# Reordering the second layer norm inside the hand-placed schedule of a fused Mamba and MoE layer

A Trainium2 kernel in Tile, reviewed for correctness before it was run.

## The reference

~~~python
import numpy as np
import jax
import jax.numpy as jnp
def _softmax(x, axis=-1):
    return jax.nn.softmax(x, axis=axis)
def _gelu(x):
    return jax.nn.gelu(x, approximate=True)
def _silu(x):
    return jax.nn.silu(x)
def _sigmoid(x):
    return jax.nn.sigmoid(x)
def _layernorm(x, axis=-1, eps=1e-05):
    m = jnp.mean(x, axis=axis, keepdims=True)
    v = jnp.var(x, axis=axis, keepdims=True)
    return (x - m) / jnp.sqrt(v + eps)
def _scatter_add(tgt, idx, src, axis=0):
    return tgt.at[idx].add(src)
def _segment_sum(src, seg, n):
    return jax.ops.segment_sum(src, seg, n)
kernel_name = 'mk_seq_preln_d1_jaxref_r8_923712'
def setup_inputs(seed: int=0):
    np.random.seed(seed)
    _w = jnp.asarray
    def _L0_attn_setup():
        import jax, jax.numpy as jnp
        import numpy as np
        D_MODEL = 128
        D_STATE = 16
        D_CONV = 4
        EXPAND = 2
        D_INNER = EXPAND * D_MODEL
        DT_RANK = (D_MODEL + 15) // 16
        BATCH = 2
        SEQLEN = 256
        key = jax.random.key(seed)
        ks = jax.random.split(key, 8)
        s = lambda k, shape, scale: jax.random.normal(k, shape, dtype=jnp.float32) * scale
        return {'x': s(ks[0], (BATCH, SEQLEN, D_MODEL), 1.0), 'W_in': s(ks[1], (D_MODEL, 2 * D_INNER), D_MODEL ** (-0.5)), 'conv_w': s(ks[2], (D_INNER, 1, D_CONV), 0.3), 'conv_b': jnp.zeros((D_INNER,), dtype=jnp.float32), 'W_x': s(ks[3], (D_INNER, DT_RANK + 2 * D_STATE), D_INNER ** (-0.5)), 'W_dt': s(ks[4], (DT_RANK, D_INNER), 2.0 * DT_RANK ** (-0.5)), 'b_dt': s(ks[5], (D_INNER,), 0.1), 'A_log': jnp.log(jnp.tile(jnp.arange(1, D_STATE + 1, dtype=jnp.float32), (D_INNER, 1))), 'D': jnp.ones((D_INNER,), dtype=jnp.float32), 'W_out': s(ks[6], (D_INNER, D_MODEL), D_INNER ** (-0.5))}
    _L0_attn_in = _L0_attn_setup()
    def _L0_ffn_setup():
        import jax, jax.numpy as jnp
        import numpy as np
        B, T, C = (4, 256, 128)
        E, FF, TOPK = (8, 256, 2)
        key = jax.random.key(seed)
        k1, k2, k3, k4 = jax.random.split(key, 4)
        s_in = 1.0 / np.sqrt(C)
        s_ff = 1.0 / np.sqrt(FF)
        return {'x': jax.random.normal(k1, (B, T, C), dtype=jnp.float32), 'gate_w': jax.random.normal(k2, (E, C), dtype=jnp.float32) * s_in, 'w1': jax.random.normal(k3, (E, FF, C), dtype=jnp.float32) * s_in, 'w2': jax.random.normal(k4, (E, C, FF), dtype=jnp.float32) * s_ff}
    _L0_ffn_in = _L0_ffn_setup()
    _d = {'L0_attn_x': _L0_attn_in['x'], 'L0_attn_W_in': _L0_attn_in['W_in'], 'L0_attn_conv_w': _L0_attn_in['conv_w'], 'L0_attn_conv_b': _L0_attn_in['conv_b'], 'L0_attn_W_x': _L0_attn_in['W_x'], 'L0_attn_W_dt': _L0_attn_in['W_dt'], 'L0_attn_b_dt': _L0_attn_in['b_dt'], 'L0_attn_A_log': _L0_attn_in['A_log'], 'L0_attn_D': _L0_attn_in['D'], 'L0_attn_W_out': _L0_attn_in['W_out'], 'L0_ffn_gate_w': _L0_ffn_in['gate_w'], 'L0_ffn_w1': _L0_ffn_in['w1'], 'L0_ffn_w2': _L0_ffn_in['w2']}
    _x0 = _d['L0_attn_x']
    _d['L0_attn_x'] = jax.random.normal(jax.random.fold_in(jax.random.key(seed), 1), (32, 256, 128), dtype=_x0.dtype)
    del _x0
    return _d
def reference(L0_attn_x, L0_attn_W_in, L0_attn_conv_w, L0_attn_conv_b, L0_attn_W_x, L0_attn_W_dt, L0_attn_b_dt, L0_attn_A_log, L0_attn_D, L0_attn_W_out, L0_ffn_gate_w, L0_ffn_w1, L0_ffn_w2):
    def _L0_attn_ref(x, W_in, conv_w, conv_b, W_x, W_dt, b_dt, A_log, D, W_out):
        import jax, jax.numpy as jnp
        import numpy as np
        D_MODEL = 128
        D_STATE = 16
        D_CONV = 4
        EXPAND = 2
        D_INNER = EXPAND * D_MODEL
        DT_RANK = (D_MODEL + 15) // 16
        BATCH = 2
        SEQLEN = 256
        dt_rank = W_dt.shape[0]
        d_state = A_log.shape[1]
        Bsz, L, _ = x.shape
        d_inner = conv_w.shape[0]
        xr = x @ W_in
        xi, res = jnp.split(xr, 2, axis=-1)
        xc = jax.lax.conv_general_dilated(xi.transpose(0, 2, 1), conv_w, window_strides=(1,), padding=[(conv_w.shape[-1] - 1, 0)], feature_group_count=d_inner) + conv_b[None, :, None]
        u = jax.nn.silu(xc.transpose(0, 2, 1))
        dbc = u @ W_x
        delta_r = dbc[..., :dt_rank]
        Bm = dbc[..., dt_rank:dt_rank + d_state]
        Cm = dbc[..., dt_rank + d_state:]
        delta = jax.nn.softplus(delta_r @ W_dt + b_dt)
        A = -jnp.exp(A_log)
        deltaA = jnp.exp(delta[..., None] * A)
        dBu = delta[..., None] * Bm[:, :, None, :] * u[..., None]
        def step(h, inp):
            dA_t, dBu_t, C_t = inp
            h = dA_t * h + dBu_t
            y_t = jnp.einsum('bdn,bn->bd', h, C_t)
            return (h, y_t)
        h0 = jnp.zeros((Bsz, d_inner, d_state), dtype=x.dtype)
        _, ys = jax.lax.scan(step, h0, (deltaA.transpose(1, 0, 2, 3), dBu.transpose(1, 0, 2, 3), Cm.transpose(1, 0, 2)))
        y = ys.transpose(1, 0, 2) + u * D
        y = y * jax.nn.silu(res)
        return y @ W_out
    def _L0_ffn_ref(x, gate_w, w1, w2):
        import jax, jax.numpy as jnp
        import numpy as np
        B, T, C = (4, 256, 128)
        E, FF, TOPK = (8, 256, 2)
        Bq, Tq, Cq = x.shape
        x_flat = x.reshape(-1, Cq)
        N = x_flat.shape[0]
        scores = x_flat @ gate_w.T
        topk_scores, topk_idx = jax.lax.top_k(scores, TOPK)
        topk_probs = jax.nn.softmax(topk_scores, axis=-1)
        cw = jnp.zeros((N, E), dtype=x_flat.dtype).at[jnp.arange(N)[:, None], topk_idx].add(topk_probs)
        y = jnp.zeros_like(x_flat)
        for e in range(E):
            h = jax.nn.silu(x_flat @ w1[e].T) @ w2[e].T
            y = y + cw[:, e:e + 1] * h
        return y.reshape(Bq, Tq, Cq)
    x = L0_attn_x
    x = x + _L0_attn_ref(_layernorm(x, axis=-1), L0_attn_W_in, L0_attn_conv_w, L0_attn_conv_b, L0_attn_W_x, L0_attn_W_dt, L0_attn_b_dt, L0_attn_A_log, L0_attn_D, L0_attn_W_out)
    x = x + _L0_ffn_ref(_layernorm(x, axis=-1), L0_ffn_gate_w, L0_ffn_w1, L0_ffn_w2)
    return x
_drawn_inputs = setup_inputs
def setup_inputs(seed=0):
    import zlib
    import numpy as np
    out = dict(_drawn_inputs(seed))
    spreads = {'L0_attn_conv_b': (0.0, 0.1), 'L0_attn_D': (1.0, 0.2)}
    factors = {'L0_attn_b_dt': 3.332}
    for name, (base, spread) in spreads.items():
        noise = np.random.default_rng([zlib.crc32(name.encode()), seed]).standard_normal(out[name].shape)
        drawn = base * np.exp(spread * noise) if base else spread * noise
        out[name] = jnp.asarray(drawn.astype(out[name].dtype))
    for name, factor in factors.items():
        out[name] = (out[name] * factor).astype(out[name].dtype)
    return out
~~~

## The kernel before

This version deadlocked:

~~~text
DeadlockException: Deadlock detected!
Tile mr_a2_614 (needed by I-615, InstTensorScalarPtr from kernel.py::228) is waiting for a slot of tag 'mr' of pool 'pw' (bufs=2); all of that tag's slots are held by mr_a0_175, mr_a1_291.
Tile rb_0_15_646 (needed by I-647, InstDMACopy from kernel.py::419) is waiting for a slot of tag 'rb' of pool 'pw' (bufs=4); all of that tag's slots are held by rb_0_12_546, rb_0_13_588, rb_0_14_624, rb_0_4_346.
If the tiles on a line above must be live at the same time, raise bufs= for their tag or give some of them another tag.
  line 722, in kernel: with tile.TileContext(nc) as tc:
~~~

~~~python
from contextlib import ExitStack
import concourse.bass as bass
import concourse.tile as tile
from concourse import mybir
from concourse.masks import make_identity
from concourse._compat import with_exitstack
F32 = mybir.dt.float32
F32R = mybir.dt.float32r
AF = mybir.ActivationFunctionType
ALU = mybir.AluOpType
AX = mybir.AxisListType
P = 128
BPT = 2
L = 256
TOK = BPT * L
Q = TOK // P
DI = 256
DC = DI // P
NS = 16
NP = NS // 2
RK = 8
KC = 4
PADL = 4
E = 8
FF = 256
FC = FF // P
EPS = 1e-5
STEPS = DC * NP
TINY = 1.1754943508222875e-38
HR = 64
DT0 = 2 * NS
ONE = DT0 + 3 * RK
EXP_SET = "natural_log_exp_and_others"
NDA = 9
NB = 4
NC_ = 4
NH = 3
NHS = 8
ON_ACT = (0, 1, 2, 6, 7)
TIMES = {
    "ldx": -26.0, "st1": -23.3, "rs1": -22.6, "mr1": -21.7, "ap1": -21.6, "tr1": -15.6,
    "hi1": -15.5, "lo1": -14.9, "cv0": -13.6, "cv1": -12.6, "u0": -11.2, "u1": -11.1,
    "wx": -11.0, "sb": -10.5, "bcd": -10.4, "rh": -9.6, "rl": -9.3, "gp0": -8.6, "gp1": -8.4,
    "gs0": -8.3, "gs1": -8.0, "zz": -7.0, "ab0": -6.7, "ab1": -6.6, "ex": -5.2, "ep": -5.0,
    "kk": -4.5, "ln": -4.3, "lk": -4.2, "de0": -3.2, "de1": -3.0,
    "dk0": -2.0, "dk1": -1.8, "dk2": -1.0, "dk3": -0.8, "dk4": 0.0, "dk5": 0.2, "dk6": 1.0,
    "dk7": 1.2, "dk8": 2.3, "dk9": 3.0, "dk10": 3.2, "dk11": 4.0, "dk12": 4.7, "dk13": 12.0,
    "dk14": 13.0, "dk15": 13.2,
    "du0": 0.05, "du1": 8.05, "ud0": 0.6, "ud1": 8.6, "yz0": 9.2, "yz1": 17.2, "yt0": 9.8,
    "yt1": 17.7, "ye0": 10.0, "ye1": 17.9,
    "ldr": 14.0, "op": 18.4, "x2": 19.2, "st2": 19.4, "rs2": 19.7, "mr2": 20.2, "ap2": 20.1,
    "tr2": 20.9, "hi2": 21.0, "lo2": 21.5, "gt": 22.0, "sc": 22.4, "r0": 22.6, "r1": 23.4,
    "r2": 23.8, "r3": 24.4, "r4": 24.6, "rx": 27.0, "rw": 27.6, "sto": 35.0,
}
IN_AT = (21.6, 22.5, 23.5, 24.3, 24.7, 25.3, 25.7, 26.1)
OUT_AT = (26.9, 27.9, 28.6, 29.6, 30.6, 31.6, 32.6, 33.6)
for _e in range(E):
    for _f in range(FC):
        TIMES[f"wi{_e}{_f}"] = IN_AT[_e] + 0.1 * _f
        TIMES[f"si{_e}{_f}"] = IN_AT[_e] + 0.2 + 0.1 * _f
    TIMES[f"wo{_e}"] = OUT_AT[_e]
    TIMES[f"as{_e}"] = TIMES[f"ad{_e}"] = max(OUT_AT[_e] + 0.6, 27.7)
    TIMES[f"aa{_e}"] = max(OUT_AT[_e] + 0.9, 28.0)
for _k in range(STEPS):
    TIMES[f"in{_k}"] = _k + 0.1
    TIMES[f"sc{_k}"] = _k + 0.55
    TIMES[f"cm{_k}"] = _k + 0.6
    TIMES[f"ys{_k}"] = _k + 2.0
    TIMES[f"rb{_k}"] = max(_k - NB, -4) + 0.6 if _k < NP else _k - NB + 0.6
    TIMES[f"rc{_k}"] = max(_k - NC_, -4) + 1.6 if _k < NP else _k - NC_ + 1.6
@with_exitstack
def mamba_moe_kernel(
    ctx: ExitStack,
    tc: tile.TileContext,
    x: bass.AP,
    w_in: bass.AP,
    conv_w: bass.AP,
    conv_b: bass.AP,
    w_x: bass.AP,
    w_dt: bass.AP,
    b_dt: bass.AP,
    a_log: bass.AP,
    d_skip: bass.AP,
    w_out: bass.AP,
    gate_t: bass.AP,
    w1_t: bass.AP,
    w2_t: bass.AP,
    marks: bass.AP,
    out: bass.AP,
):
    nc = tc.nc
    NT = x.shape[0] // TOK
    PSUM = bass.MemoryType.PSUM
    DRAM = bass.MemoryType.DRAM
    cp = ctx.enter_context(tc.tile_pool(name="const", bufs=1))
    pw = ctx.enter_context(tc.tile_pool(name="pw", bufs=2))
    ps_y = ctx.enter_context(tc.tile_pool(name="ps_y", bufs=1, space=PSUM))
    ps_u = ctx.enter_context(tc.tile_pool(name="ps_u", bufs=1, space=PSUM))
    ps_d = ctx.enter_context(tc.tile_pool(name="ps_d", bufs=1, space=PSUM))
    ps_w = ctx.enter_context(tc.tile_pool(name="ps_w", bufs=4, space=PSUM))
    dram = ctx.enter_context(tc.tile_pool(name="dram", bufs=2, space=DRAM))
    xq = x.rearrange("(n q p) d -> n p q d", q=Q, p=P)
    oq = out.rearrange("(n q p) d -> n p q d", q=Q, p=P)
    ident = cp.tile([P, P], F32, name="ident")
    cb_sb = cp.tile([P, DC], F32, name="cb_sb")
    wx_sb = cp.tile([P, DC, HR], F32, name="wx_sb")
    marks_sb = cp.tile([P, 3], F32, name="marks_sb")
    a_sb = cp.tile([P, DC, NS], F32, name="a_sb")
    dsk_sb = cp.tile([P, DC], F32, name="dsk_sb")
    mhalf = cp.tile([P, Q], F32, name="mhalf")
    thr = cp.tile([P, E, E], F32, name="thr")
    wo_sb = cp.tile([P, DC, P], F32, name="wo_sb")
    w2_sb = cp.tile([P, E, FC, P], F32, name="w2_sb")
    wc_r = [cp.tile([P, KC, DI], F32R, name=f"wc_r{k}") for k in range(2)]
    wr_r = [cp.tile([P, DI], F32R, name=f"wr_r{k}") for k in range(2)]
    w1_r = [cp.tile([P, E, FF], F32R, name=f"w1_r{k}") for k in range(2)]
    gt_r = [cp.tile([P, E], F32R, name=f"gt_r{k}") for k in range(2)]
    wdt_r = cp.tile([P, BPT, DI], F32R, name="wdt_r")
    xt1_r = [cp.tile([P, BPT, PADL + L], F32R, name=f"xt1_r{k}") for k in range(2)]
    da_bufs = [cp.tile([P, 2, BPT, L], F32, name=f"da_{k}") for k in range(NDA)]
    PARTS = ((0, 1), (1, 0), (0, 0))
    def split(parts, src):
        nc.vector.tensor_copy(parts[0], src)
        nc.vector.tensor_tensor(parts[1], src, parts[0].bitcast(F32), ALU.subtract)
    def flat(t):
        return t.rearrange("p a b -> p (a b)")
    def psw(name):
        return ps_w.tile([P, TOK], F32, tag="w", name=name)
    def big(name):
        return pw.tile([P, DC, TOK], F32, tag="hs", name=name, bufs=NHS)
    st = {i: {} for i in range(NT)}
    def load_x(i, what):
        t = st[i]["x"] = pw.tile([P, Q, P], F32, tag="x", name=f"x{what}_{i}", bufs=2)
        nc.sync.dma_start(out=t, in_=xq[i])
    def setup_first():
        load_x(0, "a")
        w_in_sb = big("w_in")[:, 0, :]
        nc.sync.dma_start(out=w_in_sb, in_=w_in)
        cwb = big("cwb").rearrange("p c (k d) -> p (c k) d", d=DI)
        nc.scalar.dma_start(out=cwb, in_=conv_w.unsqueeze(0).to_broadcast([P, KC, DI]))
        nc.scalar.dma_start(out=cb_sb, in_=conv_b)
        nc.scalar.dma_start(out=marks_sb, in_=marks)
        nc.gpsimd.memset(wx_sb, 0.0)
        wx_v = w_x.rearrange("(c p) n -> p c n", p=P)
        nc.sync.dma_start(out=wx_sb[:, :, :DT0], in_=wx_v[:, :, RK:])
        for r in range(3):
            nc.sync.dma_start(
                out=wx_sb[:, :, DT0 + r * RK : DT0 + (r + 1) * RK], in_=wx_v[:, :, :RK]
            )
        wdt = big("wdt").rearrange("p c (s d) -> p (c s) d", d=DI)[:, :BPT, :]
        nc.gpsimd.memset(wdt, 0.0)
        for s in range(BPT):
            for r in range(3):
                o = s * HR + DT0 + r * RK
                nc.sync.dma_start(out=wdt[o : o + RK, s, :], in_=w_dt)
            for r in range(2):
                o = s * HR + ONE + r
                nc.sync.dma_start(out=wdt[o : o + 1, s, :], in_=b_dt)
        al = pw.tile([P, DC, NS], F32, tag="sm0", name="al", bufs=1)
        nc.scalar.dma_start(out=al, in_=a_log)
        nc.scalar.dma_start(out=dsk_sb, in_=d_skip)
        nc.gpsimd.memset(mhalf, -0.5)
        make_identity(nc, ident)
        for t in xt1_r:
            nc.gpsimd.memset(t.bitcast(F32)[:, :, :PADL], 0.0)
        for t in da_bufs:
            nc.gpsimd.memset(t[:, :, :, 0:1], 0.0)
        nc.vector.tensor_mul(
            cwb, cwb, w_in_sb[:, :DI].unsqueeze(1).to_broadcast([P, KC, DI])
        )
        split(wc_r, cwb)
        split(wr_r, w_in_sb[:, DI:])
        wdt_h = big("wdt_h").rearrange("p c (s d) -> p (c s) d", d=DI)[:, :BPT, :].bitcast(F32R)
        nc.vector.tensor_copy(wdt_h, wdt)
        nc.vector.scalar_tensor_tensor(
            wdt_r, wdt_h.bitcast(F32), marks_sb[:, 2:3], wdt, ALU.mult, ALU.add
        )
        nc.scalar.activation(a_sb, al, AF.Exp)
        nc.vector.tensor_scalar_mul(a_sb, a_sb, -1.0)
    def setup_rest():
        nc.sync.dma_start(out=wo_sb, in_=w_out.rearrange("(c p) m -> p c m", p=P))
        gt = pw.tile([P, E], F32, tag="sm0", name="gt", bufs=1)
        nc.sync.dma_start(out=gt, in_=gate_t)
        split(gt_r, gt)
        for hf in range(2):
            w1h = big(f"w1h{hf}").rearrange("p c (e f) -> p (c e) f", f=FF)
            es = slice(hf * E // 2, (hf + 1) * E // 2)
            nc.sync.dma_start(out=w1h, in_=w1_t[:, es, :])
            split([t[:, es, :] for t in w1_r], w1h)
        nc.sync.dma_start(out=w2_sb, in_=w2_t)
        nc.gpsimd.memset(thr, -TINY)
        nc.gpsimd.affine_select(
            out=thr,
            in_=thr,
            compare_op=ALU.is_gt,
            fill=0.0,
            base=0,
            pattern=[[1, E], [-1, E]],
            channel_multiplier=0,
        )
    pieces = {}
    def piece(name, *args):
        def add(fn):
            pieces[name] = lambda i: fn(i, *args)
            return fn
        return add
    table = [None]
    def need(which):
        if which == "exp" and table[0] != "exp":
            nc.scalar.preload_act_table_set(EXP_SET)
        table[0] = which
    def ln_stats(i, src, what):
        d = st[i]
        sta = pw.tile([P, Q, 6], F32, tag="st", name=f"st_{what}{i}")
        mv = d["mv"] = pw.tile([P, Q, 2], F32, tag="mv", name=f"mv_{what}{i}")
        for q in range(Q):
            nc.vector.bn_stats(sta[:, q, :], src[:, q, :])
        for q in range(Q):
            nc.vector.bn_aggr(mv[:, q, :], sta[:, q, :])
        ve = d["ve"] = pw.tile([P, Q], F32, tag="ve", name=f"ve_{what}{i}")
        nc.vector.tensor_scalar_add(ve, mv[:, :, 1], EPS)
    def ln_rs(i, what):
        rs = st[i]["rs"] = pw.tile([P, Q], F32, tag="rs", name=f"rs_{what}{i}")
        nc.gpsimd.tensor_tensor(rs, st[i]["ve"], mhalf, ALU.pow)
    def ln_mr(i, what):
        d = st[i]
        mr = d["mr"] = pw.tile([P, Q], F32, tag="mr", name=f"mr_{what}{i}")
        nc.vector.scalar_tensor_tensor(mr, d["mv"][:, :, 0], -1.0, d["rs"], ALU.mult, ALU.mult)
    def ln_apply(i, src, what):
        d = st[i]
        xn = d["xn"] = pw.tile([P, Q, P], F32, tag="xn", name=f"xn_{what}{i}", bufs=1)
        for q in range(Q):
            nc.scalar.activation(
                xn[:, q, :],
                src[:, q, :],
                AF.Identity,
                bias=d["mr"][:, q : q + 1],
                scale=d["rs"][:, q : q + 1],
            )
    def transposes(dst, src):
        for q in range(Q):
            nc.tensor.transpose(dst[:, q * P : (q + 1) * P], src[:, q, :], ident)
    @piece("ldx")
    def _(i):
        if i > 0:
            load_x(i, "a")
    @piece("st1")
    def _(i):
        ln_stats(i, st[i]["x"], "a")
    @piece("rs1")
    def _(i):
        ln_rs(i, "a")
    @piece("mr1")
    def _(i):
        ln_mr(i, "a")
    @piece("ap1")
    def _(i):
        ln_apply(i, st[i]["x"], "a")
    @piece("tr1")
    def _(i):
        pt = st[i]["pt"] = psw(f"pt_a{i}")
        transposes(pt, st[i]["xn"])
    @piece("hi1")
    def _(i):
        v = st[i]["pt"].rearrange("p (s t) -> p s t", s=BPT)
        nc.scalar.copy(xt1_r[0][:, :, PADL:], v)
    @piece("lo1")
    def _(i):
        v = st[i]["pt"].rearrange("p (s t) -> p s t", s=BPT)
        nc.vector.tensor_tensor(
            xt1_r[1][:, :, PADL:], v, xt1_r[0].bitcast(F32)[:, :, PADL:], ALU.subtract
        )
    @piece("cv0", 0)
    @piece("cv1", 1)
    def _(i, c):
        pc = st[i]["pc", c] = psw(f"pc_{i}_{c}")
        pcv = pc.rearrange("p (s t) -> p s t", s=BPT)
        o = PADL - KC + 1
        k = 0
        for a, b in PARTS:
            for j in range(KC):
                nc.tensor.matmul(
                    pcv,
                    wc_r[a][:, j, c * P : (c + 1) * P],
                    xt1_r[b][:, :, o + j : o + j + L],
                    start=(k == 0),
                    stop=(k == 3 * KC - 1),
                )
                k += 1
    @piece("u0", 0)
    @piece("u1", 1)
    def _(i, c):
        need("silu")
        u = st[i]["u", c] = pw.tile([P, TOK], F32, tag="u", name=f"u_{i}_{c}", bufs=3)
        nc.scalar.activation(u, st[i]["pc", c], AF.Silu, bias=cb_sb[:, c : c + 1])
    @piece("wx")
    def _(i):
        d = st[i]
        pd = d["pd"] = psw(f"pd_{i}")
        for c in range(DC):
            for s in range(BPT):
                nc.tensor.matmul(
                    pd[s * HR : (s + 1) * HR, :L],
                    wx_sb[:, c, :],
                    d["u", c][:, s * L : (s + 1) * L],
                    start=(c == 0),
                    stop=(c == DC - 1),
                    skip_group_check=True,
                )
    @piece("sb")
    def _(i):
        s_sb = st[i]["s"] = pw.tile([P, L], F32, tag="s", name=f"s_{i}", bufs=1)
        nc.scalar.activation(s_sb, st[i]["pd"][:, :L], AF.Identity, bias=marks_sb[:, 0:1])
    @piece("bcd")
    def _(i):
        bc = st[i]["bc"] = dram.tile([DT0, TOK], F32, tag="bc", name=f"bc_{i}")
        for s in range(BPT):
            nc.sync.dma_start(
                out=bc[:, s * L : (s + 1) * L], in_=st[i]["s"][s * HR : s * HR + DT0, :]
            )
    @piece("rh")
    def _(i):
        rh = st[i]["rh"] = pw.tile([P, L], F32R, tag="rh", name=f"rh_{i}", bufs=1)
        nc.scalar.copy(rh, st[i]["s"])
    @piece("rl")
    def _(i):
        d = st[i]
        r = d["r"] = pw.tile([P, L], F32R, tag="r", name=f"r_{i}", bufs=1)
        nc.vector.scalar_tensor_tensor(
            r, d["rh"].bitcast(F32), marks_sb[:, 1:2], d["s"], ALU.mult, ALU.add
        )
    @piece("gp0", 0)
    @piece("gp1", 1)
    def _(i, s):
        pg = st[i]["pg", s] = psw(f"pg_{i}_{s}").rearrange("p (h d) -> p h d", h=L // P)
        for hf in range(L // P):
            for k, (a, b) in enumerate(PARTS):
                nc.tensor.matmul(
                    pg[:, hf, :],
                    xt1_r[a][:, s, PADL + hf * P : PADL + (hf + 1) * P],
                    wr_r[b],
                    start=(k == 0),
                    stop=(k == 2),
                )
    @piece("gs0", 0)
    @piece("gs1", 1)
    def _(i, s):
        need("silu")
        d = st[i]
        if s == 0:
            d["g"] = pw.tile([P, Q, DI], F32, tag="g", name=f"g_{i}")
        nc.scalar.activation(
            d["g"][:, s * (L // P) : (s + 1) * (L // P), :], d["pg", s], AF.Silu
        )
    @piece("zz")
    def _(i):
        d = st[i]
        for s in range(BPT):
            z = d["z", s] = psw(f"pz_{i}_{s}").rearrange("p (c t) -> p c t", c=DC)
            for c in range(DC):
                nc.tensor.matmul(
                    z[:, c, :], wdt_r[:, s, c * P : (c + 1) * P], d["r"], start=True, stop=True
                )
    @piece("ab0", 0)
    @piece("ab1", 1)
    def _(i, s):
        d = st[i]
        if s == 0:
            d["t"] = pw.tile([P, DC, TOK], F32, tag="t", name=f"t_{i}", bufs=1)
        nc.scalar.activation(d["t"][:, :, s * L : (s + 1) * L], d["z", s], AF.Abs)
    @piece("ex")
    def _(i):
        need("exp")
        nc.scalar.activation(st[i]["t"], st[i]["t"], AF.Exp, scale=-1.0)
    @piece("ep")
    def _(i):
        de = st[i]["de"] = pw.tile([P, DC, TOK], F32, tag="de", name=f"de_{i}")
        nc.scalar.activation(de, st[i]["t"], AF.Identity, bias=1.0)
    @piece("kk")
    def _(i):
        t = st[i]["t"]
        nc.vector.scalar_tensor_tensor(t, st[i]["de"], 1.0, t, ALU.subtract, ALU.subtract)
    @piece("ln")
    def _(i):
        need("exp")
        nc.scalar.activation(st[i]["de"], st[i]["de"], AF.Ln)
    @piece("lk")
    def _(i):
        de = st[i]["de"]
        nc.gpsimd.tensor_tensor(de, de, st[i]["t"], ALU.subtract)
    @piece("de0", 0)
    @piece("de1", 1)
    def _(i, s):
        de = st[i]["de"][:, :, s * L : (s + 1) * L]
        nc.vector.scalar_tensor_tensor(de, st[i]["z", s], 0.0, de, ALU.max, ALU.add)
    def pair(k):
        return k // NP, (k % NP if k < NP else STEPS - 1 - k)
    def da_of(i, k):
        return da_bufs[(i * STEPS + k) % NDA]
    def decays(i, k):
        need("exp")
        c, p = pair(k)
        de = st[i]["de"][:, c, :].rearrange("p (s t) -> p s t", s=BPT)
        for m in range(2):
            n = 2 * p + m
            nc.scalar.activation(
                da_of(i, k)[:, m, :, 1:], de[:, :, 1:], AF.Exp, scale=a_sb[:, c, n : n + 1]
            )
    rows = {}
    def load_rows(i, k, what):
        _, p = pair(k)
        nb, o = (NB, 0) if what == "b" else (NC_, NS)
        back = nb if what == "b" else nb - 1
        if NP <= k < NP + back:
            rows[what, i, k] = rows[what, i, STEPS - 1 - k]
            return
        r = pw.tile([P, 2, TOK], F32, tag=f"r{what}", name=f"r{what}_{i}_{k}", bufs=nb)
        o += 2 * p
        nc.sync.dma_start(
            out=r, in_=st[i]["bc"][o : o + 2, :].unsqueeze(0).to_broadcast([P, 2, TOK])
        )
        rows[what, i, k] = r
    @piece("du0", 0)
    @piece("du1", 1)
    def _(i, c):
        du = st[i]["du"] = ps_u.tile([P, TOK], F32, tag="du", name=f"du_{i}_{c}")
        nc.vector.tensor_mul(du, st[i]["de"][:, c, :], st[i]["u", c])
    def inputs(i, k):
        d = st[i]
        db = d["db"] = ps_d.tile([P, 2, TOK], F32, tag="db", name=f"db_{i}_{k}")
        nc.vector.tensor_mul(
            db, d["du"].unsqueeze(1).to_broadcast([P, 2, TOK]), rows["b", i, k]
        )
    def scan(i, k):
        d = st[i]
        h = d["h", k] = pw.tile([P, 2, TOK], F32, tag="h", name=f"h_{i}_{k}", bufs=NH)
        nc.vector.tensor_tensor_scan(
            flat(h),
            da_of(i, k).rearrange("p a b c -> p (a b c)"),
            flat(d["db"]),
            0.0,
            ALU.mult,
            ALU.add,
        )
    def weigh(i, k):
        h = st[i]["h", k]
        nc.gpsimd.tensor_tensor(h, h, rows["c", i, k], ALU.mult)
    @piece("ud0", 0)
    @piece("ud1", 1)
    def _(i, c):
        ud = st[i]["ud"] = st[i]["u", c]
        nc.scalar.activation(ud, ud, AF.Copy, scale=dsk_sb[:, c : c + 1])
    def onto_y(y, src, first, last):
        for q in range(Q):
            nc.tensor.matmul(
                y[:, q, :],
                src[:, q * P : (q + 1) * P],
                ident,
                is_transpose=True,
                start=(first and q == 0),
                stop=last,
                skip_group_check=True,
            )
    def ysum(i, k):
        d = st[i]
        c, p = pair(k)
        if k % NP == 0:
            d["y"] = ps_y.tile([P, Q, P], F32, tag="y", name=f"y_{i}_{c}")
            onto_y(d["y"], d["ud"], True, False)
        h = d.pop(("h", k))
        for m in range(2):
            onto_y(d["y"], h[:, m, :], False, k % NP == NP - 1 and m == 1)
    for k in range(STEPS):
        piece(f"dk{k}", k)(decays)
        piece(f"rb{k}", k, "b")(load_rows)
        piece(f"rc{k}", k, "c")(load_rows)
        piece(f"in{k}", k)(inputs)
        piece(f"sc{k}", k)(scan)
        piece(f"cm{k}", k)(weigh)
        piece(f"ys{k}", k)(ysum)
    @piece("yz0", 0)
    @piece("yz1", 1)
    def _(i, c):
        d = st[i]
        yz = d["yz"] = d["g"][:, :, c * P : (c + 1) * P]
        nc.vector.tensor_mul(yz, d["y"], yz)
    @piece("yt0", 0)
    @piece("yt1", 1)
    def _(i, c):
        pt = st[i]["pyt", c] = psw(f"pyt_{i}_{c}")
        transposes(pt, st[i]["yz"])
    @piece("ye0", 0)
    @piece("ye1", 1)
    def _(i, c):
        yt = st[i]["yt", c] = pw.tile([P, TOK], F32, tag=f"yt{c}", name=f"yt_{i}_{c}", bufs=1)
        nc.scalar.copy(yt, st[i]["pyt", c])
    @piece("ldr")
    def _(i):
        load_x(i, "c")
    @piece("op")
    def _(i):
        d = st[i]
        po = d["po"] = psw(f"po_{i}").rearrange("p (q d) -> p q d", q=Q)
        for q in range(Q):
            for c in range(DC):
                nc.tensor.matmul(
                    po[:, q, :],
                    d["yt", c][:, q * P : (q + 1) * P],
                    wo_sb[:, c, :],
                    start=(c == 0),
                    stop=(c == DC - 1),
                )
    @piece("x2")
    def _(i):
        d = st[i]
        x2 = d["x2"] = pw.tile([P, Q, P], F32, tag="x2", name=f"x2_{i}", bufs=2)
        nc.vector.tensor_add(x2, d["x"], d["po"])
    @piece("st2")
    def _(i):
        ln_stats(i, st[i]["x2"], "c")
    @piece("rs2")
    def _(i):
        ln_rs(i, "c")
    @piece("mr2")
    def _(i):
        ln_mr(i, "c")
    @piece("ap2")
    def _(i):
        ln_apply(i, st[i]["x2"], "c")
    @piece("tr2")
    def _(i):
        pt = st[i]["pt"] = psw(f"pt_c{i}")
        transposes(pt, st[i]["xn"])
    @piece("hi2")
    def _(i):
        d = st[i]
        d["xt"] = [
            pw.tile([P, TOK], F32R, tag=f"xt{k}", name=f"xt{k}_{i}", bufs=1) for k in range(2)
        ]
        nc.scalar.copy(d["xt"][0], d["pt"])
    @piece("lo2")
    def _(i):
        d = st[i]
        nc.vector.tensor_tensor(d["xt"][1], d["pt"], d["xt"][0].bitcast(F32), ALU.subtract)
    @piece("gt")
    def _(i):
        d = st[i]
        psc = d["psc"] = psw(f"psc_{i}")[:, : Q * E].rearrange("p (q e) -> p q e", q=Q)
        for q in range(Q):
            for k, (a, b) in enumerate(PARTS):
                nc.tensor.matmul(
                    psc[:, q, :],
                    d["xt"][a][:, q * P : (q + 1) * P],
                    gt_r[b],
                    start=(k == 0),
                    stop=(k == 2),
                )
    @piece("sc")
    def _(i):
        s = st[i]["sc"] = pw.tile([P, Q, E], F32, tag="sc", name=f"sc_{i}")
        nc.vector.tensor_copy(s, st[i]["psc"])
    @piece("r0")
    def _(i):
        d = st[i]
        s = d["sc"]
        df = d["df"] = pw.tile([P, Q, E, E], F32, tag="df", name=f"df_{i}", bufs=1)
        nc.gpsimd.tensor_tensor(
            df,
            s.unsqueeze(2).to_broadcast([P, Q, E, E]),
            s.unsqueeze(3).to_broadcast([P, Q, E, E]),
            ALU.subtract,
        )
    @piece("r1")
    def _(i):
        df = st[i]["df"]
        nc.vector.tensor_tensor(df, df, thr.unsqueeze(1).to_broadcast([P, Q, E, E]), ALU.is_gt)
    @piece("r2")
    def _(i):
        rank = st[i]["rank"] = pw.tile([P, Q, E], F32, tag="rank", name=f"rank_{i}")
        nc.vector.tensor_reduce(rank, st[i]["df"], AX.X, ALU.add)
    @piece("r3")
    def _(i):
        mx = st[i]["mx"] = pw.tile([P, Q], F32, tag="mx", name=f"mx_{i}")
        nc.vector.tensor_reduce(mx, st[i]["sc"], AX.X, ALU.max)
    @piece("r4")
    def _(i):
        d = st[i]
        ex = d["ex"] = pw.tile([P, Q, E], F32, tag="ex", name=f"ex_{i}")
        nc.vector.tensor_sub(ex, d["sc"], d["mx"].unsqueeze(2).to_broadcast([P, Q, E]))
    @piece("rx")
    def _(i):
        need("exp")
        nc.scalar.activation(st[i]["ex"], st[i]["ex"], AF.Exp)
    @piece("rw")
    def _(i):
        d = st[i]
        cw = d["cw"] = pw.tile([P, Q, E], F32, tag="cw", name=f"cw_{i}")
        nc.vector.scalar_tensor_tensor(cw, d["rank"], 2.0, d["ex"], ALU.is_lt, ALU.mult)
        sm = pw.tile([P, Q], F32, tag="sm", name=f"sm_{i}")
        nc.vector.tensor_reduce(sm, cw, AX.X, ALU.add)
        nc.vector.reciprocal(sm, sm)
        nc.vector.tensor_mul(cw, cw, sm.unsqueeze(2).to_broadcast([P, Q, E]))
    def moe_in(i, e, f):
        d = st[i]
        pf = d["pf", e, f] = psw(f"pf_{i}_{e}_{f}")
        for k, (a, b) in enumerate(PARTS):
            nc.tensor.matmul(
                pf,
                w1_r[a][:, e, f * P : (f + 1) * P],
                d["xt"][b],
                start=(k == 0),
                stop=(k == 2),
            )
    def moe_silu(i, e, f):
        need("silu")
        d = st[i]
        if f == 0:
            d["hs", e] = big(f"hs_{i}_{e}")
        nc.scalar.activation(d["hs", e][:, f, :], d["pf", e, f], AF.Silu)
    def moe_out(i, e):
        d = st[i]
        hs = d.pop(("hs", e))
        pe = d["pe", e] = psw(f"pe_{i}_{e}").rearrange("p (q d) -> p q d", q=Q)
        for q in range(Q):
            for f in range(FC):
                nc.tensor.matmul(
                    pe[:, q, :],
                    hs[:, f, q * P : (q + 1) * P],
                    w2_sb[:, e, f, :],
                    start=(f == 0),
                    stop=(f == FC - 1),
                )
    def moe_scale(i, e):
        d = st[i]
        so = d["so", e] = pw.tile([P, Q, P], F32, tag="so", name=f"so_{i}_{e}", bufs=1)
        for q in range(Q):
            nc.scalar.activation(
                so[:, q, :], d["pe", e][:, q, :], AF.Copy, scale=d["cw"][:, q, e : e + 1]
            )
    def moe_sum(i, e):
        x2 = st[i]["x2"]
        nc.gpsimd.tensor_tensor(x2, x2, st[i]["so", e], ALU.add)
    def moe_add(i, e):
        d = st[i]
        x2, cw, pe = d["x2"], d["cw"], d["pe", e]
        for q in range(Q):
            nc.vector.scalar_tensor_tensor(
                x2[:, q, :], pe[:, q, :], cw[:, q, e : e + 1], x2[:, q, :], ALU.mult, ALU.add
            )
    for e in range(E):
        for f in range(FC):
            piece(f"wi{e}{f}", e, f)(moe_in)
            piece(f"si{e}{f}", e, f)(moe_silu)
        piece(f"wo{e}", e)(moe_out)
        if e in ON_ACT:
            piece(f"as{e}", e)(moe_scale)
            piece(f"aa{e}", e)(moe_sum)
        else:
            piece(f"ad{e}", e)(moe_add)
    @piece("sto")
    def _(i):
        nc.sync.dma_start(out=oq[i], in_=st[i]["x2"])
        del st[i]
    todo = [(i * STEPS + TIMES[n], i, n) for i in range(NT) for n in pieces]
    with tc.manual_schedule():
        setup_first()
        rest = False
        for t, i, n in sorted(todo):
            if t > -9.0 and not rest:
                setup_rest()
                rest = True
            pieces[n](i)
def kernel(
    L0_attn_x,
    L0_attn_W_in,
    L0_attn_conv_w,
    L0_attn_conv_b,
    L0_attn_W_x,
    L0_attn_W_dt,
    L0_attn_b_dt,
    L0_attn_A_log,
    L0_attn_D,
    L0_attn_W_out,
    L0_ffn_gate_w,
    L0_ffn_w1,
    L0_ffn_w2,
):
    import numpy as np
    import concourse.bacc as bacc
    from concourse.bass_utils import run_bass_kernel_spmd
    def per_channel(a):
        a = np.asarray(a)
        return np.moveaxis(a.reshape((DC, P) + a.shape[1:]), 0, 1)
    marks = np.zeros((BPT, HR, 3), np.float32)
    marks[:, ONE : ONE + 2, 0] = 1.0
    marks[:, DT0 + RK : DT0 + 2 * RK, 1] = -1.0
    marks[:, DT0 + 2 * RK : DT0 + 3 * RK, 2] = -1.0
    marks[:, ONE + 1, 2] = -1.0
    arrays = {
        "x": np.asarray(L0_attn_x).reshape(-1, P),
        "w_in": np.asarray(L0_attn_W_in),
        "conv_w": np.asarray(L0_attn_conv_w).reshape(DI, KC).T,
        "conv_b": per_channel(L0_attn_conv_b),
        "w_x": np.asarray(L0_attn_W_x),
        "w_dt": np.asarray(L0_attn_W_dt),
        "b_dt": np.asarray(L0_attn_b_dt).reshape(1, DI),
        "a_log": per_channel(L0_attn_A_log),
        "d_skip": per_channel(L0_attn_D),
        "w_out": np.asarray(L0_attn_W_out),
        "gate_t": np.asarray(L0_ffn_gate_w).T,
        "w1_t": np.transpose(np.asarray(L0_ffn_w1), (2, 0, 1)),
        "w2_t": np.transpose(np.asarray(L0_ffn_w2).reshape(E, P, FC, P), (3, 0, 2, 1)),
        "marks": marks.reshape(P, 3),
    }
    arrays = {f"in_{k}": np.ascontiguousarray(v) for k, v in arrays.items()}
    nc = bacc.Bacc("TRN2", target_bir_lowering=False, num_devices=1)
    args = [
        nc.dram_tensor(k, v.shape, mybir.dt.from_np(v.dtype), kind="ExternalInput").ap()
        for k, v in arrays.items()
    ]
    o = nc.dram_tensor("out", arrays["in_x"].shape, F32, kind="ExternalOutput").ap()
    with tile.TileContext(nc) as tc:
        mamba_moe_kernel(tc, *args, o)
    r = run_bass_kernel_spmd(nc, [arrays], core_ids=[0])
    return r.results[0]["out"].reshape(np.shape(L0_attn_x))
~~~

## The change

The kernel runs a pre-norm Mamba block and a top-2 MoE over 16 groups of 512 tokens. Every piece of a group has a time in `TIMES`, and the pieces of all groups are emitted in sorted order, 16 units apart, so that three or four groups overlap. The edit sets `mr2` to 20.1 and `ap2` to 20.2, so the second norm computes its bias `-mean*rstd` before the activation that applies it. The `mr` tile of the first norm then ends its life at `ap1`, and two buffers are enough for that tag.

~~~diff
--- before.py
+++ after.py
@@ -47,9 +47,9 @@
     "dk7": 1.2, "dk8": 2.3, "dk9": 3.0, "dk10": 3.2, "dk11": 4.0, "dk12": 4.7, "dk13": 12.0,
     "dk14": 13.0, "dk15": 13.2,
     "du0": 0.05, "du1": 8.05, "ud0": 0.6, "ud1": 8.6, "yz0": 9.2, "yz1": 17.2, "yt0": 9.8,
     "yt1": 17.7, "ye0": 10.0, "ye1": 17.9,
-    "ldr": 14.0, "op": 18.4, "x2": 19.2, "st2": 19.4, "rs2": 19.7, "mr2": 20.2, "ap2": 20.1,
+    "ldr": 14.0, "op": 18.4, "x2": 19.2, "st2": 19.4, "rs2": 19.7, "mr2": 20.1, "ap2": 20.2,
     "tr2": 20.9, "hi2": 21.0, "lo2": 21.5, "gt": 22.0, "sc": 22.4, "r0": 22.6, "r1": 23.4,
     "r2": 23.8, "r3": 24.4, "r4": 24.6, "rx": 27.0, "rw": 27.6, "sto": 35.0,
 }
 IN_AT = (21.6, 22.5, 23.5, 24.3, 24.7, 25.3, 25.7, 26.1)
~~~

## The check

The check is the build for the chip, then a run in the instruction-level simulator with its race detector on. The run must end, and the outputs must be finite and agree with the reference within bounds. The ways it can end:

A. it passes
B. a data race: two accesses to the same memory (SBUF, PSUM or DRAM) that nothing orders, a PSUM bank conflict among them
C. a semaphore race: a wait that different increments can meet, or an increment or clear that is not ordered with a wait and can change what the wait sees
D. deadlock or hang: instructions wait on each other for ever, whether the build finds the cycle, the simulator stops, or the run times out
E. NaN or inf turns up in an output or on the way
F. wrong values: finite, but they differ from the reference by more than the check allows
G. a read of memory that was never written or still holds another tile's data, or an access out of bounds
H. the build refuses the kernel: no space, an operand or instruction that the hardware rules do not allow, or a check of the builder such as low-precision accumulation
I. the chip stops the program with an error

## The review, before the run

**The edit.** `ln_mr` stores `d["mr"]` and `ln_apply` reads it. At 20.1, `ap2` was emitted before `mr2`, so it read the tile of the first norm. That kept `mr_a0` live until t=20.1, while `mr_a2` wants a slot at 32-21.7=10.3.

The new order is `st2` 19.4, `rs2` 19.7, `mr2` 20.1, `ap2` 20.2. Modulo 16, `mr` now lives over 10.3–10.4 and 4.1–4.2, so two slots suffice.

**The second reported wait.** `rb_0_15` (11.6) needs row 4's slot, which `in11` (11.1) frees. `in11` sits on the Vector engine behind the blocked `mr1` of group 2 (10.3). It was a consequence and goes away.

**Slots the old build never reached (first write to last access).**
- `rb`: each load at k-3.4 follows the consumer at 0.1 past the step that frees its slot, the mirrored rows 7..4 included. The next group's row 0 (12.6) follows `in12` (12.1). Safe.
- `rc`: row 11 (8.6) takes row 4's slot, free since `cm4` (4.6). Row 15 (12.6) takes row 11's slot, free at 11.6. Safe.
- `u` (3): at 4.9 the live tiles are the old `u1` and both new ones. Exactly 3.
- `de`, `g`, `bc` (2 each): two groups overlap, never three.
- `xn` (1): 10.4–16.4 and 4.2–4.9, disjoint.
- `so` (1): each `as` follows the previous `aa`, for example 28.0 then 28.5.
- `hs` (8): eight live at 26.3. The setup tiles are dead and the next group starts at 37.8.
- `h` (3): two live.
- `y`, `du`, `db`: sequential. `yz0` 9.2 precedes `ys8` 10.0, and `yz1` 17.2 precedes 18.0.
- `da_bufs`: write k+9 always follows scan k. `dk12` 4.7 follows `sc3` 3.55, and the next group's `dk8` 18.3 follows `sc15` 15.55.

**Least trusted place: tag `w`, four PSUM banks.** Modulo 16, `pz0` and `pz1` hold two banks over 9.0–13.0. At 9.8, `wi61` and the next group's `yt0` both start while `pf60` (9.7–9.9) is live, which makes five claimants for four banks.

The last claimant waits for `si60` on the Scalar engine. `si60` needs only `wi60`, already issued on TensorE, and an `hs` slot, which is free. No Scalar instruction ahead of it needs `yt0` or `wi61`. PE therefore stalls briefly and there is no cycle, whichever way the tie sorts. The earlier message shows engines advancing independently: SP had reached I-647 while Vector stood at I-615. At 7.6 and 9.4 the count is exactly 4.

**Space.** PSUM is 1+1+2+4 = 8 banks. SBUF comes to about 80.5 kB for `const` and 130.8 kB for `pw`, 206.3 KiB together. That is just under the roughly 208 KiB which the Trainium skill's "SBUF — State Buffer" page leaves usable.

**PSUM semantics.** `onto_y` sets `start` only at the first `q == 0`. By the skill's "PSUM — Partial Sum Buffer" page this clears the whole bank's bits, so the other columns overwrite first and accumulate afterwards. The two open groups in `wx` lie in different quadrants. No Vector instruction takes two PSUM tensors as inputs, and GpSimd takes none at all.

**Races.** Tiles carry tracked dependencies. In-place `weigh`, `ud`, `yz` and the `x2` sums follow emission order, and `sto` (35.0) follows `aa7` (34.5).

**Initialisation.** The pad columns of `xt1_r`, column 0 of `da_bufs`, the spare columns of `wx_sb` and the zero rows of `wdt` are all memset.

**Numerics.** The conv fold has tap offset t-3+j, which is right. The three-product F32R splits, the `log1p` correction in `kk`/`lk` and the tie rule in `thr` all match the reference. `rw` (27.6) precedes the first use of `cw` (27.7).

**Builder.** The deadlock arose on leaving `TileContext`, so every instruction had already been traced once. The edit adds no new operand.

Chances: A 82%, B 2%, C 1%, D 6%, E 1%, F 4%, G 1%, H 2%, I 1%.
Forecast: A

## The result

The version passed the check.

## Why

**The `mr` slots.** In emission order, `mr_a0` is first written at -21.7, `mr_a1` at -5.7 and `mr_a2` at 10.3 (`"mr1": -21.7`, plus 16 per group). Before the change, `ap2` stood at 20.1 and `mr2` at 20.2, so `bias=d["mr"][:, q : q + 1]` in the `ap2` of group 0 still read `mr_a0`. The holder's last reader therefore came at 20.1, after the waiter at 10.3.

That reader also needs `rs2` (19.7), which needs `st2` (19.4) on the Vector engine, queued behind the blocked write of `mr_a2`. This is the cycle. The deadlock report agrees: `mr_a2_614` waits and `mr_a0_175, mr_a1_291` hold both slots.

With `"mr2": 20.1, "ap2": 20.2`, `ap2` reads the tile written 0.1 before it. Each `mr` tile then lives for 0.1 of a step, and two slots are ample.

The old order would also have combined a new `rs` with the bias of the first norm. Wrong values would be expected from it, had the build got that far (not run).

**The `rb` line of the report was a consequence.** `rb_0_15` is loaded at 11.6 and takes the slot of row 4, which `in11` frees at 11.1. `in11` follows the blocked `mr_a2` write on Vector. The holders listed, rows 12, 13, 14 and 4, are those expected if Vector passed `in10` (10.1) and stopped at 10.3. No `rb` count was changed, and the new version passed.

**Tag `w`, four banks.** All its tiles are first written by TensorE. Modulo 16, `pz0` and `pz1` hold two banks from 9.0 until `de0` (12.8) and `de1` (13.0), and `pf60`, `wi61` and the next group's `yt0` all meet at 9.8. The fifth claimant waits for `si60` at 9.9. `si60` precedes `ye0` (10.0) on the Scalar engine and needs `wi60`, already issued, and an `hs` slot, which is free. If `yt0` sorts last and `ye0` had stood before `si60`, `yt0` would wait for `si60`, `si60` for `ye0`, and `ye0` for `yt0` (not run).

**Tag `u`, three slots.** At 4.9 the old `u1` and both new tiles are live. The old `u1` is held until `ys8` (10.0), which needs `ud1` (8.6) on Scalar. With `bufs=2` the new `u1` would block Scalar at 4.9, ahead of `ud1`, and nothing would free the slot (not run).

**Tag `y`, one bank.** `yz0` (9.2) reads the first sum before `ys8` (10.0) opens the next. Inside `onto_y`, `start=(first and q == 0)` clears the bank's written-bits once. A `start` at every `q` would clear the bits of the column groups just written, so the next call would overwrite the `u * D` term in the first three of them instead of adding to it. A `start` in any later call would lose partial sums (not run).

**In-place updates.** `weigh`, `ud`, `yz` and the `x2` sums follow emission order. `rw` (27.6) precedes the first use of `cw` (27.7), and `sto` (35.0) follows `aa7` (34.5).

**Not settled.** The pass shows that the outputs lie within bounds, not by what margin. It does not show which of the tied pieces at 9.8 waited or for how long. No run leaves out the F32R splits or the `log1p` correction, so their need is not shown.

## On a chip

The Trainium skill's "PSUM — Partial Sum Buffer" page says that an fp32 transpose set the written-bits in its tests, but it does not plainly show fp32 transposes adding onto one another, on which `onto_y` relies. The activation pages give a measured error of up to 165 ULP for `exp` on the chip over [1, 2), and nothing shown says how the simulator rounds it or how near the top-2 ranking comes to ties. Neither point was tried on a chip here.

## The review in hindsight

The forecast was right. The step that decided it was reading `d["mr"]` through the emission order. At 20.1 the old `ap2` still named the first norm's tile, and `mr_a2` wanted its slot at 10.3. The review also explained the `rb` line of the report by engine order instead of treating it as a second fault: "It was a consequence and goes away." It then counted several of the tags whose later slots the old build had not reached, and worked through the one oversubscribed place, tag `w` at 9.8, down to the Scalar instruction that frees a bank.

There is one real thin spot. The splits, the `log1p` correction and the tie rule got a single sentence, that they "all match the reference", with no figures. Since the earlier version stopped in the build, no run shown had tested them, so this claim carried more weight than its length suggests. The pass bears it out only within the check's bounds.

## What to carry to other kernels

In a hand-ordered schedule, a reader emitted before its writer can silently take the previous tile under that name, and so stretch that tile's life; check every producer and consumer time as a pair. When a deadlock report names several tags, first find the instruction that would free each waiter's slot and place it in its engine's order, because it may merely be queued behind another waiter. After such a fix, count the slots of every tag over the part of the schedule that the blocked build never reached.
